# A change to a kernel

A Trainium2 kernel in raw Bass. Each change is traced through the code before it is run; then its result is given, and at the end why.

## The kernel

This version passes the check below. Parts that the changes do not touch are left out, as marked.

~~~python
from contextlib import ExitStack
import concourse.bass as bass
from concourse import mybir
F32 = mybir.dt.float32
BF16 = mybir.dt.bfloat16
ALU = mybir.AluOpType
ACT = mybir.ActivationFunctionType
AX = mybir.AxisListType
C = 128
B = 16
HW = 32
N = HW * HW
T = B * N
CH = 512
# ... lines 15 to 33 left out
    def sb(self, name, shape, dt=F32):
        return self.ctx.enter_context(self.nc.sbuf_tensor(f"{self.tag}_{name}", shape, dt))
# ... lines 36 to 52 left out
def phase_constants(nc, K):
    with Mem(nc, "const") as m:
        s = m.sem("step")
        with nc.Block() as block:
            @block.gpsimd
            def _(g):
                step = Chain(g, s)
                step(g.memset(K["ident"][:, :], 1.0))
                step(g.memset(K["ones"][:, :], 1.0))
# ... lines 62 to 69 left out
def rsqrt_eps(g, step, K, out, var, eps):
    n = out.shape[-1]
    step(g.tensor_scalar(out, var, float(eps), None, ALU.add))
    step(g.tensor_tensor(out, out, K["neghalf"][:, 0:n], ALU.pow))
def phase_conv(nc, K, D, X):
    P = HW + 2
# ... lines 76 to 78 left out
    with Mem(nc, "conv") as m:
# ... lines 80 to 90 left out
        img = [m.sb(f"img{u}", [C, P, P], BF16) for u in range(2)]
# ... lines 92 to 117 left out
        with nc.Block() as block:
# ... lines 119 to 169 left out
            def _(v):
# ... lines 171 to 196 left out
                step(v.tensor_scalar(RDEV, RDEV, M1, None, ALU.subtract))
# ... lines 198 to 207 left out
                step(v.tensor_scalar(BB1, C0, M1, S1, ALU.subtract, ALU.mult))
                step(v.tensor_scalar(BB1, BB1, B1v, None, ALU.add))
# ... lines 210 to 216 left out
                step(v.tensor_scalar(wrow[:, :], wrow[:, :], WM, None, ALU.subtract))
                step(v.reduce_sum(WM, wrow[:, :], AX.X))
                step(v.tensor_scalar(WM, WM, 1.0 / NW, None, ALU.mult))
                step(v.tensor_scalar(wtmp[:, :], wrow[:, :], WM, None, ALU.subtract))
# ... lines 221 to 224 left out
                step(v.tensor_reduce(SW, wrow[:, :], AX.X, ALU.add, apply_absolute_value=True))
# ... lines 226 to 243 left out
                step(v.tensor_scalar(ONEMA, PA, -1.0, 1.0, ALU.mult, ALU.add))
                step(v.tensor_scalar(T2, C0, T2C, None, ALU.add))
                v.sem_inc(coef2_ready, 1)
                with v.Fori(0, B // 2) as i:
                    for u in range(2):
# ... lines 249 to 251 left out
                        v.scalar_tensor_tensor(yb, xb, sm[:, 4, bass.ds(b, 1)], yb, ALU.mult, ALU.add)\
# ... lines 253 to 257 left out
                        v.scalar_tensor_tensor(xb, negpart[u][:, :], ONEMA, xb, ALU.mult, ALU.add)\
# ... lines 259 to 306 left out
SIDE = 36
# ... lines 308 to 311 left out
MARGIN = 1
# ... lines 313 to 315 left out
def tap_weights(w_dw):
# ... lines 317 to 321 left out
    for g, (gy, gx) in enumerate(PLACES):
        for t, (py, px) in enumerate(PATTERN):
            y, x = gy + py, gx + px
            if 0 <= y < 5 and 0 <= x < 5 and (y, x) not in seen:
                seen.add((y, x))
# ... lines 327 to 340 left out
SLOT = {0: [("tp", "agg", 0)], 1: [("tp", "agg", 1)], 2: [("tp", "agg", 2)], 3: [("tp", "agg", 3)],
        5: [("vk", "agg")], 7: [("den",), ("nb", 0)],
# ... lines 343 to 356 left out
def phase_linatt(nc, K, D, X):
    with Mem(nc, "la") as m:
# ... lines 359 to 403 left out
        def window(u, p, dy, dx, rows=HW):
            at = MARGIN + dy * SIDE + dx
            return pad[u][:, p, at:at + rows * SIDE].rearrange("c (y x) -> c y x", x=SIDE)[:, :, 0:HW]
# ... lines 407 to 423 left out
        with nc.Block() as block:
# ... lines 425 to 460 left out
            def _(pe):
# ... lines 462 to 471 left out
                def group(b, n, i):
# ... lines 473 to 478 left out
                    at = MARGIN + (gy + 16 * h) * SIDE + gx
                    for j in range(4):
                        view = rep[:, p - 1, j, at:at + 16 * SIDE].rearrange("c (y x) -> c y x", x=SIDE)
# ... lines 482 to 491 left out
                def work(step, b, u, last):
# ... lines 493 to 514 left out
                    elif kind == "den":
# ... lines 516 to 558 left out
            def _(v):
# ... lines 560 to 576 left out
                def work(step, b, u, last):
# ... lines 578 to 597 left out
                    elif kind == "den":
                        v.wait_ge(den_ready, b + 1)
                        v.tensor_scalar(rec[:, :], dp[0:64, :], EPS_ATT, None, ALU.add).then_inc(den_read, 1)
# ... lines 601 to 609 left out
                def tap(b, u, t):
# ... lines 611 to 615 left out
                    else:
                        v.wait_ge(tap_done, TAPS * b + t)
                        v.scalar_tensor_tensor(out, image, taps[:, t:t + 1], out, ALU.mult, ALU.add).then_inc(tap_done, 1)
# ... lines 619 to 691 left out
def phase_linatt_norm(nc, K, D, X):
    with Mem(nc, "lan") as m:
# ... lines 694 to 697 left out
        S, T0, V = (cv[:, i:i + 1] for i in range(3))
# ... lines 699 to 704 left out
        with nc.Block() as block:
# ... lines 706 to 716 left out
            def _(g):
# ... lines 718 to 721 left out
                rsqrt_eps(g, step, K, S, mv[:, 1:2], EPS)
                g.sem_inc(s_ready, 1)
            @block.vector
            def _(v):
# ... lines 726 to 730 left out
                step(v.tensor_mul(S, S, par[:, 0:1]))
                step(v.tensor_mul(T0, S, mv[:, 0:1]))
# ... lines 733 to 740 left out
            def _(a):
                a.wait_ge(coef_ready, 1)
                with a.Fori(0, NT // 2) as i:
                    for u in range(2):
                        a.wait_ge(y_in[u], 16 * i + 16)
                        a.activation(y[u][:, :], y[u][:, :], ACT.Identity, bias=T0, scale=S).then_inc(lin_ready, 1)
# ... lines 747 to 756 left out
class LayerNorm:
    def __init__(self, m, K, X, r=2):
        self.K, self.X, self.r = K, X, r
# ... lines 760 to 795 left out
    def gpsimd(self, g, n, u):
# ... lines 797 to 799 left out
        g.tensor_tensor(rstd, self.mv[u][:, :, 1], self.K["eps"][:, :], ALU.add).then_inc(self.gp, 1)
# ... lines 801 to 827 left out
def phase_attn_prep(nc, K, D, X):
    R = 4
    with Mem(nc, "ap") as m:
# ... lines 831 to 837 left out
        left = [[m.sb(f"left{w}{z}", [C, CH]) for z in range(2)] for w in range(R)]
# ... lines 839 to 848 left out
        with nc.Block() as block:
            @block.sync
            def _(sp):
                for dst, src in ((wq, "wq_s"), (wk, "wk_s"), (wqr, "wq_rT"), (wkr, "wk_retT")):
                    sp.dma_start(dst[:, :], D[src]).then_inc(w_in, 16)
# ... lines 854 to 865 left out
            def _(g):
# ... lines 867 to 871 left out
                def lows(n, w):
                    for z in range(2):
                        g.wait_ge(mid, 2 * n + z + 1)
                        g.tensor_tensor(part[w][:, z, 2, :], left[w][z][:, :], part[w][:, z, 1, :], ALU.subtract).then_inc(low, 1)
# ... lines 876 to 885 left out
                pe.matmul(pw[:, :], wqr[:, :], wkr[:, :], start=True, stop=True).then_inc(wu_mm, 1)
                pe.wait_ge(w_ready, 2)
                pe.wait_ge(w_in, 80)
                def step(n, u, last):
                    ln.tensor_back(pe, n, u)
                    if ahead(n):
                        ln.tensor_front(pe, n + 2, u)
                    pe.wait_ge(ln.saved, n + 1)
                    for z, w in enumerate((wq, wk)):
                        wait_if(pe, left1, 2 * n - 1 + z)
                        pe.matmul(pz[z][:, :], w[:, :], xc[u][:, :], start=True, stop=True).then_inc(z_ready, 1)
                    for h in range(2):
                        wait_if(pe, uv_saved, 2 * n - 1 + h)
                        for r in range(2):
                            k = 2 * h + r
                            done = pe.matmul(puv[h][:, r, :], xc[u][:, k * C:(k + 1) * C], wuv[:, :], start=True, stop=True)
                        done.then_inc(uv_ready, 1)
                for n in range(2):
                    ln.tensor_front(pe, n, n)
                over(pe, NCH, step)
            @block.vector
            def _(v):
                step = Chain(v, vec)
                v.wait_ge(w_in, 80)
                v.wait_ge(m_ready, 1)
                step(v.tensor_mul(wkr[:, :], wkr[:, :], mask16[:, :]))
                v.sem_inc(w_ready, 1)
                v.wait_ge(wu_mm, 1)
                v.tensor_copy(wuv[:, 0:C], pw[:, :]).then_inc(w_ready, 1)
                def step(n, w, last):
                    u = w % 2
                    wait_if(v, uv_ready, 2 * n - 2)
                    ln.vector_save(v, n, xc[u][:, :])
                    if not isinstance(n, int) or n > 0:
                        results(n - 1, (w - 1) % R)
                    if ahead(n):
                        ln.vector_stats(v, n + 2, u)
                def results(n, w):
                    for z in range(2):
                        v.wait_ge(high, 2 * n + z + 1)
                        wait_if(v, low, 2 * (n - R) + z + 1)
                        v.scalar_tensor_tensor(left[w][z][:, :], pz[z][:, :], SCALE if z == 0 else 1.0,
                                               part[w][:, z, 0, :], ALU.mult, ALU.subtract).then_inc(left1, 1)
                    for h in range(2):
                        v.wait_ge(uv_ready, 2 * n + h + 1)
                        wait_if(v, u_out[w], 16 // R * (n - w))
                        v.tensor_copy(us[w][:, 2 * h:2 * h + 2, :], puv[h][:, :, :]).then_inc(uv_saved, 1)
                for n in range(2):
                    ln.vector_stats(v, n, n)
                over(v, NCH, step, R, 2)
                results(NCH - 1, R - 1)
            @block.scalar
            def _(a):
                def step(n, w, last):
                    if not isinstance(n, int) or n > 0:
                        mids(n - 1, (w - 1) % R)
                    if not last:
                        ln.scalar(a, n + 1, (w + 1) % 2)
                    if ahead(n, 3):
                        ln.sync(a, n + 3, (w + 1) % 2)
                    for z in range(2):
                        a.wait_ge(z_ready, 2 * n + z + 1)
                        wait_if(a, z_out[w], 16 // R * (n - w))
                        a.activation(part[w][:, z, 0, :], pz[z][:, :], ACT.Copy, scale=SCALE if z == 0 else 1.0).then_inc(high, 1)
                def mids(n, w):
                    for z in range(2):
                        a.wait_ge(left1, 2 * n + z + 1)
                        a.copy(part[w][:, z, 1, :], left[w][z][:, :]).then_inc(mid, 1)
                for n in range(2):
                    ln.sync(a, n, n)
                ln.scalar(a, 0, 0)
                ln.sync(a, 2, 0)
                over(a, NCH, step, R)
                mids(NCH - 1, R - 1)
# ... lines 960 to 965 stand in the diff
EXP_AT = (28, 12)
SUM_AT = (30, 14)
ROWS_AT = (17, 1)
def side_work(k, first, last):
    post = not first
    work = []
    if post:
        if k == ROWS_AT[1]:
            work.append(("rows", 1))
        for n in range(4):
            if k == TOKENS_AT[0] + n:
                work.append(("tokens", 1, n))
        for h in range(2):
            if k == BACK_AT[h]:
                work.append(("back", h))
            if k == WOUT_AT[h]:
                work.append(("wout", h))
    for n in range(4):
        if k == TOKENS_AT[1] + n:
            work.append(("tokens", 0, n))
    if not last:
        if k == ROWS_AT[0]:
            work.append(("rows", 0))
        work += [("max", n) for n in range(QUAD * k, QUAD * k + QUAD)]
    return work
TAIL = ([("tokens", 1, n) for n in range(4)] + [("back", 0), ("wout", 0), ("back", 1), ("wout", 1)])
def phase_attn(nc, K, D, X):
    SIDE0 = MAX_UNITS + 2
    SIDE1 = sum(len(side_work(k, True, False)) for k in range(STEPS))
    SIDE2 = sum(len(side_work(k, False, False)) for k in range(STEPS))
    SIDE3 = sum(len(side_work(k, False, True)) for k in range(STEPS))
    assert SIDE2 % 2 == 0
# ... lines 998 to 1004 stand in the diff
        ub = [m.sb(f"ub{h}", [C, 4, C]) for h in range(2)]
        prod = m.sb("prod", [C, 4, 2 * C])
        oc = m.sb("oc", [C, CH])
        wout = m.sb("wout", [C, C])
        sim = m.sb("sim", [C, 32, 2])
        sm1 = m.sb("sm1", [C, 32])
# ... lines 1011 to 1017 stand in the diff
        num = m.ps("num", [C, CH])
        den = m.ps("den", [C, CH])
        w_in, const_ready = m.sem("w_in"), m.sem("const_ready")
        op_in = [[m.sem(f"op_in{u}{z}") for z in range(2)] for u in range(2)]
        row_in = [[m.sem(f"row_in{u}{z}") for z in range(2)] for u in range(2)]
        u_in = [m.sem("u_in0"), m.sem("u_in1")]
        rv_in = [m.sem("rv_in0"), m.sem("rv_in1")]
        side_ready, side_saved = m.sem("side_ready"), m.sem("side_saved")
        s_ready, p_ready, pv_done = m.sem("s_ready"), m.sem("p_ready"), m.sem("pv_done")
        pair_done, den_done = m.sem("pair_done"), m.sem("den_done")
        num_saved, den_saved = m.sem("num_saved"), m.sem("den_saved")
        row_step, row_ready = m.sem("row_step"), m.sem("row_ready")
# ... lines 1030 to 1035 stand in the diff
            return SIDE2 * b + SIDE0 + SIDE1 - SIDE2
        def is_first(b):
            return isinstance(b, int) and b == 0
        def side_at(b, what, last=False):
            n = 0
            for k in range(STEPS):
                for w in side_work(k, is_first(b), last):
                    n += 1
                    if w == what:
                        return side_base(b) + n
            raise ValueError(what)
        TAIL_BASE = SIDE0 + SIDE1 + SIDE2 * (B - 2) + SIDE3
        def back_at(b, h):
            if isinstance(b, int) and b == B:
                return TAIL_BASE + TAIL.index(("back", h)) + 1
            return side_at(b, ("back", h), isinstance(b, int) and b == B - 1)
        def bank_of(b, at):
            return (SIDE0 + at) % 2 if is_first(b) else (SIDE0 + SIDE1 + at) % 2
        def loads(b, u):
            return 96 * (b - u) + 192
        def rows_count(b, u):
            return 24 * (b - u) + 48
        with nc.Block() as block:
            @block.sync
            def _(sp):
                sp.dma_start(wout[:, :], D["w_out"]).then_inc(w_in, 16)
                def load(b, u, z):
                    for side_of, (dst, terms) in enumerate(((qo[u], Q_TERMS), (ko[u], K_TERMS))):
                        for i, t in enumerate(terms):
                            sp.dma_start(dst[DH * i:DH * i + DH, QUAD * z:QUAD * z + QUAD, :],
                                         D["qk"][side_of, t, 64 * z:64 * z + 64, bass.ds(b * N, N)]
                                         .rearrange("(s d) n -> d s n", d=DH)).then_inc(op_in[u][z], 16)
                def rows(b, u, z):
                    sp.wait_ge(row_ready, 2 * b + z + 1)
                    for t in range(3):
                        sp.dma_start(qo[u][KQ + t:KQ + t + 1, QUAD * z:QUAD * z + QUAD, :], mrow[z][:, t, :])\
                          .then_inc(row_in[u][z], 16)
                def values_of(b, u):
                    sp.dma_start(rvt[u][:, :, :], D["u"][:, bass.ds(8 * b, 8), C:C + RVW]).then_inc(rv_in[u], 16)
                def search_of(b, h):
                    sp.dma_start(ub[h][:, :, :], D["u"][:, bass.ds(8 * b + 4 * h, 4), 0:C]).then_inc(u_in[h], 16)
                for z in range(2):
                    load(0, 0, z)
                values_of(0, 0)
                for z in range(2):
                    load(1, 1, z)
                for z in range(2):
                    rows(0, 0, z)
                def slot(b, u, last):
                    if not last and not is_first(b):
                        sp.wait_ge(s_ready, 64 * b)
                        load(b + 1, 1 - u, 1)
                    if not last:
                        wait_if(sp, pv_done, 32 * b)
                        values_of(b + 1, 1 - u)
                    if not is_first(b):
                        rows(b, u, 1)
                        if not isinstance(b, int) or b > 1:
                            sp.wait_ge(side_ready, side_at(b - 1, ("back", 1)))
                        search_of(b - 1, 1)
                        sp.wait_ge(side_ready, side_at(b, ("back", 0), last))
                    if not last:
                        rows(b + 1, 1 - u, 0)
                    search_of(b, 0)
                    if not isinstance(b, int) or b < B - 2:
                        sp.wait_ge(s_ready, 64 * b + 48)
                        load(b + 2, u, 0)
                over(sp, B, slot)
                sp.wait_ge(side_ready, side_at(B - 1, ("back", 1), True))
                search_of(B - 1, 1)
            @block.gpsimd
            def _(g):
                for u in range(2):
                    g.memset(ko[u][KQ:KM, :, :], 1.0).then_inc(const_ready, 1)
# ... lines 1110 to 1117 stand in the diff
                    heads = prod[:, :, :].rearrange("p i (s d) -> p (i s) d", d=DH)
                    nv = numT[h][:, :, :].rearrange("p i (s r d) -> p (i s) r d", r=RH, d=DH)
                    pv = prod[:, :, :].rearrange("p i (s r d) -> p (i s) r d", r=RH, d=DH)
                    rec = recT[h]
                    if part == 0:
                        g.wait_ge(side_saved, tokens)
                        g.wait_ge(u_in[h], 16 * b + 16)
                        step(g.tensor_tensor(pv, nv, ub[h][:, :, :].rearrange("p i (s o d) -> p (i s) o d", o=1, d=DH)
                                             .to_broadcast([C, 32, RH, DH]), ALU.mult))
                    elif part == 1:
                        for w in (8, 4, 2):
                            step(g.tensor_tensor(heads[:, :, 0:w], heads[:, :, 0:w], heads[:, :, w:2 * w], ALU.add))
                    elif part == 2:
                        step(g.tensor_tensor(sim[:, :, :].rearrange("p s r -> p (s r)"), heads[:, :, 0], heads[:, :, 1], ALU.add))
                        step(g.tensor_tensor(sim[:, :, :], sim[:, :, :],
                                             rec[:, :].rearrange("p (s o) -> p s o", o=1).to_broadcast([C, 32, 2]), ALU.mult))
                        step(g.tensor_tensor(sm1[:, :], sim[:, :, 0], sim[:, :, 1], ALU.subtract))
                        g.sem_inc(sim_ready, 1)
                    elif part == 3:
                        g.wait_ge(e_ready, 2 * b + h + 1)
                        g.tensor_tensor(sm1[:, :], sim[:, :, 0], sim[:, :, 1], ALU.add).then_inc(esum_ready, 1)
                    elif part == 4:
                        g.wait_ge(rsum_ready, 2 * b + h + 1)
                        step(g.tensor_tensor(sm1[:, :], sm1[:, :], rec[:, :], ALU.mult))
                        step(g.tensor_tensor(sim[:, :, :], sim[:, :, :],
                                             sm1[:, :].rearrange("p (s o) -> p s o", o=1).to_broadcast([C, 32, 2]), ALU.mult))
                    elif part == 5:
                        step(g.tensor_tensor(heads, numT[h][:, :, :].rearrange("p i (s d) -> p (i s) d", d=DH),
                                             sim[:, :, :].rearrange("p s (r o) -> p (s r) o", o=1).to_broadcast([C, 64, DH]),
                                             ALU.mult))
                    else:
                        step(g.tensor_tensor(ub[h][:, :, :].rearrange("p i (s d) -> p (i s) d", d=DH),
                                             pv[:, :, 0, :], pv[:, :, 1, :], ALU.add))
                        g.sem_inc(out_ready, 1)
                def slot(b, u, last):
                    post = not is_first(b)
                    for i in range(16):
                        pair(b, i)
                        if i == 0 and post:
                            retrieve(b - 1, 0, 6, None)
                        if 2 <= i <= 8 and post:
                            retrieve(b - 1, 1, i - 2, side_at(b, ("tokens", 1, 3), last))
                        if i >= 10:
                            retrieve(b, 0, i - 10, side_at(b, ("tokens", 0, 3), last))
                over(g, B, slot)
                retrieve(B - 1, 0, 6, None)
                for part in range(7):
                    retrieve(B - 1, 1, part, TAIL_BASE + 4)
            @block.tensor
            def _(pe):
                pe.wait_ge(w_in, 16)
                pe.wait_ge(const_ready, 2)
                def fill(w, b, u, at, bank):
                    wait_if(pe, side_saved, at - 1)
                    kind = w[0]
                    if kind == "max":
                        s, rest = divmod(w[1], 16)
                        i, h = divmod(rest, 2)
                        return pe.matmul(side[bank][:, :], qo[1 - u][0:KQ, s, i * C:(i + 1) * C],
                                         ko[1 - u][0:KQ, s, h * CH:(h + 1) * CH], start=True, stop=True)
                    if kind == "rows":
                        z = w[1]
                        pe.wait_ge(row_step, 4 * (2 * (b + 1 - z) + z) + 1)
                        return pe.matmul(side[bank][0:32, 0:C], negmax[:, 32 * z:32 * z + 32], K["ident"][:, :], start=True, stop=True)
                    if kind == "tokens":
                        h, n = w[1], w[2]
                        pe.wait_ge(num_saved, 4 * (b - h) + 2 * h + 2)
                        pe.wait_ge(den_saved, 4 * (b - h) + 2 * h + 2)
                        for q in range(4):
                            last = pe.transpose(side[bank][:, q * C:(q + 1) * C], sums[:, q, n * C:(n + 1) * C], K["ident"][:, :])
                        return last
                    if kind == "back":
                        h = w[1]
                        pe.wait_ge(out_ready, 2 * b + h - 1)
                        for r in range(4):
                            last = pe.transpose(side[bank][:, r * C:(r + 1) * C], ub[h][:, r, :], K["ident"][:, :])
                        return last
                    pe.wait_ge(side_saved, back_at(b, w[1]))
                    return pe.matmul(side[bank][:, :], wout[:, :], oc[:, :], start=True, stop=True)
                def scores(b, u, k, hp):
                    g, j = divmod(k, 8)
                    half, quad = divmod(g, 2)
                    wait_if(pe, p_ready, 64 * b + 2 * k - 1 + hp)
                    if j == 0 and half == 0 and hp == 0:
                        pe.wait_ge(row_in[u][quad], rows_count(b, u))
                    for i in range(2):
                        s = QUAD * quad + 2 * hp + i
                        last = pe.matmul(S[hp][:, i, :], ko[u][:, s, j * C:(j + 1) * C],
                                         qo[u][:, s, half * CH:(half + 1) * CH], start=True, stop=True)
                    last.then_inc(s_ready, 1)
                def values(b, u, k):
                    g, j = divmod(k, 8)
                    if k == 0:
                        pe.wait_ge(rv_in[u], 8 * (b - u) + 16)
                    if j == 0:
# ... lines 1213 to 1219 stand in the diff
                    j = (k - 2) % 8
                    if j == 0:
# ... lines 1222 to 1228 stand in the diff
                    pe.wait_ge(op_in[0][z], 192)
                    for n in range(64 * z, 64 * z + 64):
                        fill(("max", n), -1, 1, n + z, (n + z) % 2).then_inc(side_ready, 1)
                    fill(("rows", z), z - 1, 1, 64 + 65 * z, (64 + 65 * z) % 2).then_inc(side_ready, 1)
                def slot(b, u, last):
                    first = is_first(b)
                    at = 0
                    if first:
                        for k in range(2):
                            for hp in range(2):
                                scores(b, u, k, hp)
                    for k in range(STEPS):
                        if not last and k % 16 == 0:
                            pe.wait_ge(op_in[1 - u][k // 16], loads(b + 1, 1 - u))
                        work = side_work(k, first, last)
                        for part in range(3):
                            for w in work[(part * len(work) + 1) // 3:((part + 1) * len(work) + 1) // 3]:
                                fill(w, b, u, side_base(b) + at, bank_of(b, at)).then_inc(side_ready, 1)
                                at += 1
                            if part < 2:
                                if k + 2 < STEPS:
                                    scores(b, u, k + 2, part)
                                elif not last:
                                    scores(b + 1, 1 - u, k + 2 - STEPS, part)
                        values(b, u, k)
                        if k % 2 == 0 and not (first and k == 0):
                            totals(b, k)
                over(pe, B, slot)
                totals(B, 0)
                for at, w in enumerate(TAIL):
                    fill(w, B, 0, TAIL_BASE + at, (TAIL_BASE + at) % 2).then_inc(side_ready, 1)
            @block.vector
            def _(v):
                def drain(w, b, u, at, bank):
                    kind = w[0]
                    v.wait_ge(side_ready, at + 1)
                    if kind == "max":
                        n = w[1]
                        v.reduce_max(mx[:, n // 2, n % 2:n % 2 + 1], side[bank][:, :], AX.X).then_inc(side_saved, 1)
                        if n % 64 == 63:
                            z = n // 64
                            v.wait_ge(side_saved, at + 1)
                            v.tensor_reduce(negmax[:, 32 * z:32 * z + 32], mx[:, 32 * z:32 * z + 32, :], AX.X, ALU.max, negate=True)\
                             .then_inc(row_step, 1)
                    elif kind == "rows":
                        z = w[1]
                        of, of_u = (b + 1, 1 - u) if z == 0 else (b, u)
                        base = 4 * (2 * of + z)
# ... lines 1277 to 1289 stand in the diff
                        if n == 0:
                            wait_if(v, out_ready, 2 * b - 1 - h)
                        v.tensor_copy(numT[h][:, n, :], side[bank][:, 0:2 * C])
                        v.reciprocal(recT[h][:, 8 * n:8 * n + 8], side[bank][:, 2 * C::32]).then_inc(side_saved, 1)
                    elif kind == "back":
                        v.tensor_copy(oc[:, :], side[bank][:, :]).then_inc(side_saved, 1)
                    else:
                        xb = X[:, bass.ds((b - 1) * N + w[1] * CH, CH)]
                        v.tensor_tensor(xb, xb, side[bank][:, :], ALU.add).then_inc(side_saved, 1)
                def invert(job):
                    v.wait_ge(esum_ready, job + 1)
                    v.reciprocal(sm1[:, :], sm1[:, :]).then_inc(rsum_ready, 1)
                for z in range(2):
                    for n in range(64 * z, 64 * z + 64):
                        drain(("max", n), -1, 1, n + z, (n + z) % 2)
                    drain(("rows", z), z - 1, 1 - z, 64 + 65 * z, (64 + 65 * z) % 2)
                def slot(b, u, last):
                    first = is_first(b)
                    at = 0
                    for k in range(STEPS):
                        if k == SUM_AT[1] and not first:
                            invert(2 * b - 1)
                        if k == SUM_AT[0]:
                            invert(2 * b)
                        for w in side_work(k, first, last):
                            drain(w, b, u, side_base(b) + at, bank_of(b, at))
                            at += 1
                over(v, B, slot)
                for at, w in enumerate(TAIL):
                    if w == ("back", 1):
                        invert(2 * B - 1)
                    drain(w, B, 0, TAIL_BASE + at, (TAIL_BASE + at) % 2)
            @block.scalar
            def _(a):
                def exps(b, k):
                    if k % 2 == 0:
# ... lines 1326 to 1332 stand in the diff
                        a.wait_ge(pv_done, 32 * b + 8 * g + 8)
                        if quad == 0 and (half or not is_first(b)):
                            a.wait_ge(side_ready, side_at(b, ("tokens", 1 - half, 3), isinstance(b, int) and b == B - 1))
                        a.copy(sums[:, quad, :], num[:, :]).then_inc(num_saved, 1)
                    else:
                        a.wait_ge(den_done, 16 * b + 4 * g + 4)
                        a.copy(sums[:, 2 + quad, :], den[:, :]).then_inc(den_saved, 1)
                def softmax2(job):
                    a.wait_ge(sim_ready, job + 1)
                    a.activation(sim[:, :, 0], sm1[:, :], ACT.Relu, scale=-1.0).then_inc(far_ready, 1)
                    a.activation(sim[:, :, 1], sm1[:, :], ACT.Relu).then_inc(far_ready, 1)
                    a.wait_ge(far_ready, 2 * job + 2)
                    a.activation(sim[:, :, :], sim[:, :, :], ACT.Exp, scale=-SCALE).then_inc(e_ready, 1)
                def slot(b, u, last):
                    first = is_first(b)
                    if first:
                        exps(b, 0)
                    for k in range(STEPS):
                        if k % 8 < 2 and (k >= 8 or not first):
                            if k >= 8:
                                save(b, k // 8 - 1, k % 8)
                            else:
                                save(b - 1, 3, k % 8)
                        if k + 1 < STEPS:
                            exps(b, k + 1)
                        elif not last:
                            exps(b + 1, 0)
                        if k == EXP_AT[1] and not first:
                            softmax2(2 * b - 1)
                        if k == EXP_AT[0]:
                            softmax2(2 * b)
                over(a, B, slot)
                for what in range(2):
                    save(B - 1, 3, what)
                softmax2(2 * B - 1)
def phase_norm(nc, K, X, Y, tag, tokens=None):
    with Mem(nc, tag) as m:
        R = 4
        ln = LayerNorm(m, K, X, R)
        tok_out = [m.sem(f"tok_out{u}") for u in range(R)]
        with nc.Block() as block:
            @block.sync
            def _(sp):
                over(sp, NCH, lambda n, u, last: ln.sync(sp, n, u), R)
            @block.gpsimd
            def _(g):
                over(g, NCH, lambda n, u, last: ln.gpsimd(g, n, u), R)
            @block.scalar
            def _(a):
                def step(n, u, last):
                    if tokens is None:
                        ln.scalar(a, n, u)
                        return
                    wait_if(a, tok_out[u], 16 // R * (n - u))
                    ln.scalar(a, n, u)
                    a.wait_ge(ln.xt_ready, n + 1)
                    a.dma_start(tokens[bass.ds(n * CH, CH), :].rearrange("(r p) c -> p r c", p=C), ln.xt[u][:, :, :])\
                     .then_inc(tok_out[u], 16)
                over(a, NCH, step, R)
                if tokens is not None:
                    for u in range(R):
                        a.wait_ge(tok_out[u], 16 * NCH // R)
            @block.tensor
            def _(pe):
                def step(n, u, last):
                    ln.tensor_back(pe, n, u)
                    if ahead(n, R):
                        ln.tensor_front(pe, n + R, u)
                for n in range(R):
                    ln.tensor_front(pe, n, n)
                over(pe, NCH, step, R)
            @block.vector
            def _(v):
                def step(n, u, last):
# ... lines 1407 to 1425 left out
def phase_router(nc, K, D, Y, wcol, b2w):
    with Mem(nc, "rt") as m:
# ... lines 1428 to 1447 left out
        NM, SUM, V1, V2, R1, S = (cv[:, i:i + 1] for i in range(6))
        with nc.Block() as block:
            @block.sync
            def _(sp):
                for dst, src in ((rw, "router_wT"), (pwx, "pwx"), (pw6, "pw6"), (b2, "ffn_b2")):
                    sp.dma_start(dst[:, :], D[src]).then_inc(w_in, 16)
# ... lines 1454 to 1471 left out
            def _(a):
                a.wait_ge(max_ready, 1)
                a.activation(p[:, :], pl[:, :], ACT.Exp, bias=NM, accum_out=SUM).then_inc(act, 1)
            @block.vector
            def _(v):
# ... lines 1477 to 1489 left out
                for value, onehot in ((V1, oh1), (V2, oh2)):
# ... lines 1491 to 1494 left out
                    step(v.scalar_tensor_tensor(p[:, :], onehot[:, :], -2.0, p[:, :], ALU.mult, ALU.add))
                step(v.tensor_add(S, V1, V2))
                step(v.reciprocal(S, S))
                step(v.tensor_mul(V1, V1, S))
                step(v.tensor_mul(V2, V2, S))
                step(v.tensor_scalar(t1[:, :], oh1[:, :], V1, None, ALU.mult))
                step(v.scalar_tensor_tensor(t1[:, :], oh2[:, :], V2, t1[:, :], ALU.mult, ALU.add))
# ... lines 1502 to 1513 left out
def phase_ffn(nc, K, D, X, Y, wcol, b2w):
    R = 4
    LEAD = 2
    with Mem(nc, "ff") as m:
# ... lines 1518 to 1527 left out
        with nc.Block() as block:
# ... lines 1529 to 1568 left out
            def _(v):
# ... lines 1570 to 1574 left out
                def batch(b, u, last):
                    for half in range(2):
                        v.wait_ge(h_used, ITEMS * b + FT * (half + 1))
                        xb = X[:, bass.ds(b * N + half * CH, CH)]
                        v.scalar_tensor_tensor(xb, po[half][:, :], b2w[:, bass.ds(b, 1)], xb, ALU.add, ALU.add)\
# ... lines 1580 to 1586 left out
def phase_gqa(nc, K, D, X, Y):
    GH = G8 * H4
    TL = N // C
    with Mem(nc, "gq") as m:
# ... lines 1591 to 1623 left out
        with nc.Block() as block:
            @block.sync
            def _(sp):
                for dst, src in ((wk, "Wk"), (wqT, "WqT"), (wvT, "WvT"), (wo, "Wo")):
                    sp.dma_start(dst[:, :, :], D[src]).then_inc(w_in, 16)
                for dst, src in ((bkT, "bkT"), (bvT, "bvT"), (bqT, "bqT"), (bo, "bo")):
                    sp.dma_start(dst[:, :], D[src]).then_inc(w_in, 16)
# ... lines 1631 to 1635 left out
            def _(pe):
# ... lines 1637 to 1652 left out
                pe.matmul(pc[:, :], K["ones"][:, :], bk_[:, :, :].rearrange("p i b -> p (i b)"), start=True, stop=True).then_inc(prep_mm, 1)
# ... lines 1654 to 1661 left out
                def sums(b):
                    pe.wait_ge(w_ready, b + 1)
                    pe.matmul(pws[:, :, :], K["ones"][:, :], sc[:, :, :], start=True, stop=True).then_inc(ws_mm, 1)
# ... lines 1665 to 1678 left out
            def _(a):
                with a.Fori(0, B) as b:
                    a.wait_ge(sub_ready2, b + 1)
                    a.activation(sc[:, :, :], sc[:, :, :], ACT.Exp, scale=C ** -0.5).then_inc(e_ready, 1)
            @block.vector
            def _(v):
# ... lines 1685 to 1691 left out
                step0(v.tensor_tensor(ksum[:, :, :], pc[:, 0:G8 * B].rearrange("p (g b) -> p g b", b=B),
                                      bkT[:, :].rearrange("p (g o) -> p g o", o=1).to_broadcast([C, G8, B]), ALU.add))
# ... lines 1694 to 1705 left out
                for dst, src in ((sw, pa), (sb_, pc)):
                    for h in range(H4):
                        step0(v.tensor_copy(dst[:, :, h * G8:(h + 1) * G8],
                                            src[:, :].rearrange("p (g h b) -> p h b g", h=H4, b=B)[:, h, :, :]))
                v.sem_inc(prep_done, 1)
                scv = sc[:, :, :].rearrange("p t (h g) -> p (t h) g", g=G8)
                def below_max(b, st):
                    v.wait_ge(s_mm, b + 1)
                    wait_if(v, ws_mm, b)
                    v.tensor_tensor(sc[:, :, :], psc[:, :, :], sb_[:, bass.ds(b, 1), :].to_broadcast([C, TL, GH]), ALU.add)\
# ... lines 1716 to 1718 left out
                    v.tensor_tensor(scv, scv, red[:, :].rearrange("p (t o) -> p t o", o=1).to_broadcast([C, TL * H4, G8]),
                                    ALU.subtract).then_inc(sub_ready2, 1)
# ... lines 1721 to 1740 left out
                def step(b, u, last):
# ... lines 1742 to 1748 left out
                    for h in range(2):
                        v.wait_ge(o_mm, 2 * b + h + 1)
                        xb = X[:, bass.ds(b * N + h * CH, CH)]
                        v.scalar_tensor_tensor(xb, po[h][:, :], bias[u][:, :], xb, ALU.add, ALU.add).then_inc(x_ready, 1)
# ... lines 1753 to 1758 left out
def phase_route(nc, K, D, Y, ids, ws):
    with Mem(nc, "sk") as m:
# ... lines 1761 to 1781 left out
        before = m.sb("before", [C, E8, NT])
# ... lines 1783 to 1805 left out
        def flat(bank):
            return bank[:, :, :].rearrange("p t e -> p (t e)")
# ... lines 1808 to 1811 left out
        with nc.Block() as block:
# ... lines 1813 to 1837 left out
            def _(pe):
# ... lines 1839 to 1857 left out
                for i in range(ITERS):
                    pe.wait_ge(v_ready, i + 1)
                    pe.matmul(pr[:, :], K["ones"][:, :], part[:, :], start=True, stop=True).then_inc(pe_s, 1)
# ... lines 1861 to 1876 left out
                for e in range(E8):
                    h, at = e // 4, slice((e % 4) * C, (e % 4 + 1) * C)
                    for bank, source in ((pp, onehot), (pq, upto), (pw, wE)):
                        last = pe.transpose(flat(bank[h])[:, at], source[:, e, :], K["ident"][:, :])
# ... lines 1881 to 1894 left out
            def _(v):
# ... lines 1896 to 1918 left out
                step(v.tensor_tensor(tmp[:, :, :], bc_t(ss[:, :]), tmp[:, :, :], ALU.subtract))
                step(v.tensor_tensor(tmp[:, :, :], tmp[:, :, :], bc_t(uu[:, :]), ALU.mult))
                step(v.tensor_scalar(tmp[:, :, :], tmp[:, :, :], -1.0, 1.0, ALU.mult, ALU.add))
                step(v.tensor_tensor(tmp[:, :, :], tmp[:, :, :], cg[:, :, :], ALU.subtract))
                step(v.scalar_tensor_tensor(tmp[:, :, :].rearrange("p t e -> p (t e)"), cg[:, :, :].rearrange("p t e -> p (t e)"), 0.5,
                                            tmp[:, :, :].rearrange("p t e -> p (t e)"), ALU.is_gt, ALU.mult))
                step(v.tensor_tensor(cg[:, :, :], cg[:, :, :], tmp[:, :, :], ALU.add))
# ... lines 1926 to 1937 left out
                step(v.tensor_scalar(need[:, :], cnt[:, :], -1.0, float(TOP), ALU.mult, ALU.add))
# ... lines 1939 to 1944 left out
                for e in range(E8):
                    step(v.tensor_tensor_scan(cum[:, e, :], tot[:, :, e], zero[:, :], 0.0, ALU.add, ALU.add))
                for h in range(2):
                    step(v.tensor_tensor(tot[:, 64 * h:64 * h + 64, :], pp[h][:, :, :], tot[:, 64 * h:64 * h + 64, :], ALU.subtract))
                step(v.tensor_tensor(tot[:, :, :], tot[:, :, :], cum[:, :, :].rearrange("p e t -> p t e"), ALU.add))
                step(v.tensor_tensor(tot[:, :, :], tot[:, :, :], bc_e(need[:, :]), ALU.is_lt))
                step(v.tensor_tensor(tot[:, :, :], tot[:, :, :], mask[:, :, :], ALU.mult))
                step(v.tensor_tensor(G[:, :, :], G[:, :, :], tot[:, :, :], ALU.add))
                step(v.reduce_sum(uu[:, :], G[:, :, :], AX.X))
                step(v.tensor_scalar(uu[:, :], uu[:, :], 1.0, None, ALU.add))
# ... lines 1955 to 1961 left out
                for h in range(2):
                    tiles = slice(64 * h, 64 * h + 64)
                    step(v.tensor_copy(tot[:, tiles, :], pq[h][:, :, :]))
                    step(v.tensor_tensor(upto[:, :, tiles], pp[h][:, :, :].rearrange("p t e -> p e t"),
                                         mask[:, tiles, :].rearrange("p t e -> p e t"), ALU.add))
                for e in range(E8):
                    step(v.tensor_tensor_scan(cum[:, e, :], tot[:, :, e], zero[:, :], 0.0, ALU.add, ALU.add))
                step(v.tensor_scalar(before[:, :, :], cum[:, :, :], slot[:, :], None, ALU.is_le))
                step(v.tensor_tensor(onehot[:, :, 1:NT], before[:, :, 0:NT - 1], before[:, :, 1:NT], ALU.subtract))
                step(v.tensor_scalar(onehot[:, :, 0:1], before[:, :, 0:1], -1.0, 1.0, ALU.mult, ALU.add))
# ... lines 1972 to 1975 left out
                step(v.tensor_scalar(rank[:, :], base[:, :], -1.0, slot[:, :], ALU.mult, ALU.add))
                v.wait_ge(pe_s, ITERS + 3)
                for h in range(2):
                    four = slice(4 * h, 4 * h + 4)
                    for dst, bank in ((onehotT[:, four, :], pp), (rows[:, four, 0, :], pq), (rows[:, four, 1, :], pw)):
                        step(v.tensor_copy(dst, flat(bank[h]).rearrange("p (k n) -> p k n", n=C)))
# ... lines 1982 to 1987 left out
                step(v.scalar_tensor_tensor(ids[:, :], tile_of[:, :], float(C), tok[:, :], ALU.mult, ALU.add))
# ... lines 1989 to 1993 left out
def phase_experts(nc, K, D, X, ids, ws):
    TI = N // C
    with Mem(nc, "ex") as m:
# ... lines 1997 to 2009 left out
        with nc.Block() as block:
            @block.gpsimd
            def _(g):
# ... lines 2013 to 2015 left out
                for e in range(E8):
# ... lines 2017 to 2019 left out
                    g.indirect_dma_start(D["res"], bass.IndirectOffsetOnAxis(ap=ids[:, e:e + 1], axis=0), give[:, e, :], None,
                                         compute_op=ALU.add).then_inc(added, 16)
# ... lines 2022 to 2050 left out
            def _(v):
# ... lines 2052 to 2057 left out
                def step(b, u, last):
                    for h in range(2):
                        v.wait_ge(x_mm, 2 * b + h + 1)
                        xb = X[:, bass.ds(b * N + h * CH, CH)]
                        v.tensor_tensor(xb, xb, px[u][h][:, :, :].rearrange("p r c -> p (r c)"), ALU.add).then_inc(x_ready, 1)
# ... lines 2063 to 2071 left out
def build(nc, D):
    with ExitStack() as ctx:
        def sb(name, shape, dt=F32):
            return ctx.enter_context(nc.sbuf_tensor(name, shape, dt))
        K = {"ident": sb("ident", [C, C]), "ones": sb("ones", [C, C]),
# ... lines 2077 to 2159 left out
~~~

## The check

Each version is built for the chip and then run in the instruction-level simulator with its race detector on. The run must end, and the outputs must be finite and agree with the reference within bounds. A version can fail by a data race, a semaphore race, a deadlock, NaN or inf, wrong values, a read of memory that it has not written, or a refusal by the build. The simulator fills memory that was never written with NaN and refuses most reads of bytes that still belong to an earlier tile.

## Change 1, to the kernel above

~~~diff
--- before.py
+++ after.py
@@ -960,6 +960,8 @@
 STEPS = 32
 MAX_UNITS = 128
 QUAD = 4
+SLOTS = 4
+SKEW = 274
 TOKENS_AT = (2, 18)
 BACK_AT = (5, 22)
 WOUT_AT = (6, 23)
@@ -998,7 +1000,7 @@
     with Mem(nc, "at") as m:
         qo = [m.sb(f"qo{u}", [KM, SH, N], BF16) for u in range(2)]
         ko = [m.sb(f"ko{u}", [KM, SH, N], BF16) for u in range(2)]
-        P = [m.sb(f"P{u}", [C, QUAD, CH]) for u in range(4)]
+        P = m.sb("P", [C, QUAD, SLOTS * CH + SKEW])
         sums = m.sb("sums", [C, 4, CH])
         numT = [m.sb(f"numT{h}", [C, 4, 2 * C]) for h in range(2)]
         recT = [m.sb(f"recT{h}", [C, 32]) for h in range(2)]
@@ -1011,7 +1013,6 @@
         mx = m.sb("mx", [C, SH * 8, 2])
         negmax = m.sb("negmax", [C, SH * 8])
         rvt = [m.sb(f"rvt{u}", [C, 8, RVW]) for u in range(2)]
-        mleft = m.sb("mleft", [32, C])
         mrow = [m.sb(f"mrow{z}", [32, 3, C], BF16) for z in range(2)]
         side = [m.ps(f"side{u}", [C, CH]) for u in range(2)]
         S = [m.ps(f"S{u}", [C, 2, CH]) for u in range(2)]
@@ -1030,6 +1031,9 @@
         far_ready = m.sem("far_ready")
         post_step, sim_ready, e_ready, esum_ready, rsum_ready, out_ready = (
             m.sem(x) for x in ("post_step", "sim_ready", "e_ready", "esum_ready", "rsum_ready", "out_ready"))
+        def slot_of(k):
+            at = k % SLOTS * CH
+            return P[:, :, at:at + CH]
         def side_base(b):
             if isinstance(b, int) and b == 0:
                 return SIDE0
@@ -1110,8 +1114,8 @@
                 def pair(b, i):
                     g.wait_ge(p_ready, 64 * b + 4 * i + 4)
                     g.wait_ge(pv_done, 32 * b + 2 * i + 1)
-                    a = 2 * i % 4
-                    g.tensor_tensor(P[a][:, :, :], P[a][:, :, :], P[a + 1][:, :, :], ALU.add).then_inc(pair_done, 1)
+                    a = 2 * i % SLOTS
+                    g.tensor_tensor(slot_of(a), slot_of(a), slot_of(a + 1), ALU.add).then_inc(pair_done, 1)
                 def retrieve(b, h, part, tokens):
                     done = (0, 1, 4, 7, 7, 9, 10)[part]
                     step = Chain(g, post_step, 11 * (2 * b + h) + done)
@@ -1213,7 +1217,7 @@
                         wait_if(pe, num_saved, 4 * b + g)
                     pe.wait_ge(p_ready, 64 * b + 2 * k + 2)
                     for i in range(QUAD):
-                        last = pe.matmul(num[32 * i:32 * i + 32, :], rvt[u][:, j, :], P[k % 4][:, i, :],
+                        last = pe.matmul(num[32 * i:32 * i + 32, :], rvt[u][:, j, :], slot_of(k)[:, i, :],
                                          start=(j == 0), stop=(j == 7))
                     last.then_inc(pv_done, 1)
                 def totals(b, k):
@@ -1222,7 +1226,7 @@
                         wait_if(pe, den_saved, 4 * b + k // 8)
                     pe.wait_ge(pair_done, 16 * b + k // 2)
                     for i in range(QUAD):
-                        last = pe.matmul(den[32 * i:32 * i + 32, :], K["ones"][:, 0:32], P[(k - 2) % 4][:, i, :],
+                        last = pe.matmul(den[32 * i:32 * i + 32, :], K["ones"][:, 0:32], slot_of(k - 2)[:, i, :],
                                          start=(j == 0), stop=(j == 6))
                     last.then_inc(den_done, 1)
                 for z in range(2):
@@ -1277,13 +1281,14 @@
                         src = side[bank][0:32, 0:C]
                         if not isinstance(of, int) or of > 0:
                             v.wait_ge(row_in[1 - of_u][z], rows_count(of - 1, 1 - of_u))
+                        left = side[bank][0:32, C:2 * C]
                         v.tensor_copy(mrow[z][:, 0, :], src).then_inc(row_step, 1)
                         v.wait_ge(row_step, base + 2)
-                        v.tensor_tensor(mleft[:, :], src, mrow[z][:, 0, :], ALU.subtract).then_inc(row_step, 1)
+                        v.tensor_tensor(left, src, mrow[z][:, 0, :], ALU.subtract).then_inc(row_step, 1)
                         v.wait_ge(row_step, base + 3)
-                        v.tensor_copy(mrow[z][:, 1, :], mleft[:, :]).then_inc(row_step, 1)
+                        v.tensor_copy(mrow[z][:, 1, :], left).then_inc(row_step, 1)
                         v.wait_ge(row_step, base + 4)
-                        v.tensor_tensor(mrow[z][:, 2, :], mleft[:, :], mrow[z][:, 1, :], ALU.subtract).then_inc(row_ready, 1)
+                        v.tensor_tensor(mrow[z][:, 2, :], left, mrow[z][:, 1, :], ALU.subtract).then_inc(row_ready, 1)
                         v.sem_inc(side_saved, 1)
                     elif kind == "tokens":
                         h, n = w[1], w[2]
@@ -1326,7 +1331,7 @@
                         wait_if(a, den_done, 16 * b + k // 2 - 1)
                     for hp in range(2):
                         a.wait_ge(s_ready, 64 * b + 2 * k + hp + 1)
-                        a.activation(P[k % 4][:, 2 * hp:2 * hp + 2, :], S[hp][:, :, :], ACT.Exp).then_inc(p_ready, 1)
+                        a.activation(slot_of(k)[:, 2 * hp:2 * hp + 2, :], S[hp][:, :, :], ACT.Exp).then_inc(p_ready, 1)
                 def save(b, g, what):
                     half, quad = divmod(g, 2)
                     if what == 0:
~~~

### Trace

1. The hunks in order.
- Constants: `SLOTS = 4` and `SKEW = 274` are added.
- Allocation: four tensors `P0..P3`, each `[C, 4, 512]` fp32, become one `P` of `[C, 4, 4*512 + 274]` = `[128, 4, 2322]`.
- Allocation: `mleft`, `[32, 128]` fp32 in SBUF, is removed.
- New helper `slot_of(k)` returns `P[:, :, at:at + CH]` with `at = k % SLOTS * CH`.
- GpSimd `pair`: `P[a]` and `P[a + 1]` become `slot_of(a)` and `slot_of(a + 1)`.
- PE `values` and `totals`: the moving operand comes from `slot_of(k)` or `slot_of(k - 2)`.
- Vector `drain`, kind "rows": the residual moves to `left = side[bank][0:32, C:2 * C]`, in PSUM.
- Scalar `exps`: the output is `slot_of(k)[:, 2 * hp:2 * hp + 2, :]`.

2. Space. `P` took 4·8192 = 32768 B per partition and now takes 4·2322·4 = 37152 B, so it grows by 4384 B. `mleft` gives back 512 B, for a net of 3872 B. The large parts are X 65536 (T = 16384, taken as fp32), `qo`/`ko` 4·16384 = 65536 (SH = 8 from `negmax`), `P` 37152, `sums` 8192, `numT` 8192, `ub` 4096, `prod` 4096, `oc` 2048 and `rvt` 2048 (32 columns). These come to 196896 B. The printed small tensors (`recT`, `wout`, `sim`, `sm1`, `mx`, `negmax`, `mrow`) add 3456 B, giving 200352 B. `ident` and `ones` add 1024 B, giving 201376 B. About 208 KiB = 212992 B is usable, leaving about 11.6 KB. The remaining residents in `build` are not all printed, but those visible are narrow. No overflow follows from the printed lines.

3. Slot arithmetic. Does precedence break the offset? `k % SLOTS * CH` is `(k % 4) * 512`: k=0 gives 0, k=1 gives 512, k=31 gives 1536, with end 2048 ≤ 2322. `totals(B, 0)` uses k−2 = −2, and −2 % 4 = 2 gives 1024, the same slot as `P[(k-2) % 4]`. In `pair`, i=0 gives a=0 with slots 0 and 1; i=1 gives a=2 with slots 2 and 3; i=15 gives a = 30 % 4 = 2. All agree with the old indices.

4. Do slots overlap now that they share a tensor? Row q of slot s covers elements 2322·q + 512·s up to +512. Slot 3 ends at 2322·q + 2048, below the next row at 2322·(q+1). The bytes are disjoint. Their bounding ranges interleave, but an access is its pattern. `sim` is also used through interleaved slices. The 274 skew columns are never read, so no unwritten byte reaches an operand.

5. Operand form. `slot_of(k)[:, i, :]` is 512 contiguous fp32. The Exp output has a row step of 2322 elements and runs of 512, with partitions from dim 0 only. GpSimd's add has three SBUF patterns of the same shape `[128, 4, 512]`. All are legal, and every wait (`p_ready`, `pv_done`, `pair_done`, `den_done`) is unchanged, so the P half keeps its ordering.

6. The "rows" operands. `src` is `side[bank][0:32, 0:C]`, and `left` is the next 128 columns of the same bank. The subtraction reads `src` (PSUM) and `mrow[z][:, 0, :]` (SBUF) and writes fp32 to PSUM. The last subtraction reads `left` (PSUM) and `mrow` (SBUF). The Trainium skill's PSUM page allows a Vector instruction one PSUM tensor input and requires 4-byte writes; both hold. Width 2C = 256 ≤ 512, so it stays in bounds.

7. Can writing `left` hit an earlier reader? The bank's previous drain was number at−2, which incremented `side_saved`. The "rows" fill passed `wait_if(pe, side_saved, at - 1)`, and Vector then passed `v.wait_ge(side_ready, at + 1)`. The old reduction is therefore finished and PE's rows matmul has landed. The fill at+1 goes to the other bank. The write of `left` is ordered.

8. Reads of `left` inside the drain. For z=0 in the prologue, `base` = 0. The max reduction brings `row_step` to 1, the copy to 2, the subtraction to 3 and the second copy to 4. `v.wait_ge(row_step, base + 3)` orders the copy after the write of `left`, and `base + 4` orders the last subtraction after the copy. These reads see finished data.

9. When is the bank released? The last lines are
`v.tensor_tensor(mrow[z][:, 2, :], left, mrow[z][:, 1, :], ALU.subtract).then_inc(row_ready, 1)`
`v.sem_inc(side_saved, 1)`.
The subtraction signals `row_ready`; `side_saved` comes from a separate instruction, with no wait on `row_ready` between them. The PSUM page of the Trainium skill states that a sequencer-only semaphore operation waits only for prior instructions to be dispatched, so its increment can fire while they are still running. Before the change this was harmless: the last read of the side bank was the `mleft` subtraction, whose completion is covered by the `base + 3` wait, and the final subtraction touched SBUF only. Now the final subtraction reads the side bank after the last wait.

10. Who takes the bank? In the prologue, rows z=0 is at=64, bank 0. The z=1 max fills start at n=64, at = 65, bank 1, needing `side_saved` ≥ 64, which the drain of at=63 gives. Next is n=65, at = 66, bank 0, needing `side_saved` ≥ 65. The value after 64 drains is 64, and only `v.sem_inc(side_saved, 1)` makes it 65. PE then issues `pe.matmul(side[0][:, :], ..., start=True)`, which writes all 512 columns on 128 partitions, including `[0:32, 128:256]`, the bytes of `left`.

11. Does another edge close it? `row_ready` is awaited by sync in `rows(b, u, z)`; PE meets its result only through `row_in[u][quad]` in `scores`, issued after all prologue fills. `side_ready` ≥ 67 is Vector waiting on PE, the wrong direction. `op_in[0][1]` concerns the loads. `row_step` is awaited by PE only in "rows" fills, the next at 129. None orders the final subtraction before the matmul at 66.

12. A middle trip. At k=17 rows z=0 is drained at some index m, and the fill m+2 in the same bank needs `side_saved` ≥ m+1, again supplied by the bare increment. The k=1 rows z=1 has the same form. The gap recurs for every batch.

13. Weighing. The shared P, its offsets and the PSUM operands hold. The unordered pair is Vector's read of `left` in the final "rows" subtraction against PE's write of fill at+2, first met at at=66 in the prologue. Both touch one bank and quadrant and the same bytes. The order is missing on every schedule, so a race detector should report it before any value is compared; wrong values would need the actual overlap. The forecast is a data race, with the doubt that the simulator may treat the bare increment as following completion.

Verdict before the run: it fails with a data race (chance of passing: 14 in 100).

### Result

The version failed with a data race.

~~~text
PsumBankConflict: PSUM bank conflict (core 0): PE WRITE(at_side0) and the earlier DVE READ(at_side0) both use PSUM bank 0, partitions 0-31, and nothing orders them: the earlier instruction is DVE instruction #1447 and engine PE is only synchronized with DVE instructions through #1446.
Prior Instruction I-12738 : DVE TensorTensor wait:S[at_row_step]>=4 out=[dt.bfloat16@at_mrow0_set+256:[[384, 32], [1, 128]]] in=[dt.float32@at_side0_set+128:[[512, 32], [1, 128]], dt.bfloat16@at_mrow0_set+128:[[384, 32], [1, 128]]] op=AluOpType.subtract  update:S[at_row_ready]++1
Current Instruction I-7066 :  PE Matmult wait:S[at_side_saved]>=65 out=[dt.float32@at_side0_set:[[512, 128], [1, 512]]] in=[dt.bfloat16@at_ko0_set+4608:[[8192, 96], [1, 512]], dt.bfloat16@at_qo0_set+4096:[[8192, 96], [1, 128]]] start_tensor_calc=True stop_tensor_calc=True tile_size=(128, 128) tile_position=(0, 0)  update:S[at_side_ready]++1
~~~

## Trying a fix

Steps 9 and 10 found this. DVE #1447 is the z=0 subtraction after `row_step` >= 4, reading `at_side0_set+128`; PE's `side_saved` >= 65 is satisfied by the bare increment, so ordering stops at #1446. The release needs #1447's completion, signalled by `row_ready`.

~~~diff
--- before.py
+++ after.py
@@ -1290,4 +1290,5 @@
                         v.wait_ge(row_step, base + 4)
                         v.tensor_tensor(mrow[z][:, 2, :], left, mrow[z][:, 1, :], ALU.subtract).then_inc(row_ready, 1)
+                        v.wait_ge(row_ready, 2 * of + z + 1)
                         v.sem_inc(side_saved, 1)
                     elif kind == "tokens":
~~~

The wait holds `side_saved` until the last read of `left` completes. Its counts are 1 and 2 in the prologue, 3 at k=17 of batch 0 and 4 at k=1 of batch 1, matching sync's formula. Vector waits only on its own earlier increment, so no cycle arises. No space is added. The remaining doubt is that the run stopped before the interleaved slots of `P` were exercised; their bytes are disjoint and their waits unchanged. Chance of passing: 86 in 100.

The patched version passed the check.

The pass confirms that the release of the bank now follows the final read, and that the later trips and the shared `P` bring no fault in the simulator; the patched version was not run on a chip. The patch cures the fault and keeps the whole change. Vector gives up starting its next instruction behind that subtraction. Putting `side_saved` on the subtraction and sending `row_ready` after a wait on it would also serve.

## Why change 1 failed

The deciding rule is in the Trainium skill's page on PSUM: a semaphore increment carried by a sequencer instruction can fire while earlier engine instructions are in flight. Before the change the bank's last read was the subtraction into `mleft`, which the `base + 3` wait covered. That page also makes a TensorE write beside a VectorE read of one bank and quadrant a hardware error, so a chip is exposed too; not run.

The trace in hindsight. The trace's forecast was right. Step 9 decided it, by separating the increment on the subtraction from the bare `side_saved` one, and step 10 named the very pair reported. The result bears out step 11's claim that no other edge orders the pair, at this point in the prologue. Step 12's later trips were not reached by the failing run; the patched version ran through them with the wait in place. Step 2 assumed the dtype of X and left unprinted residents of `build` uncounted; the kernel did build. The pass agrees with steps 3 to 5 on the shared `P`.

To carry over. When a scratch buffer moves into memory that a separate semaphore instruction releases, a PSUM bank or any other, check that the instructions now touching that memory are known by a wait or an explicit drain to be complete before that release, or put the release on the last of them.
